# A change to a kernel

A Trainium2 kernel in Tile. Each change is traced through the code before it is run; then its result is given, and at the end why.

## The inputs

From the reference program:

~~~python
kernel_name = 'mk_gnn_preln_d1_gnn_r8_08bc4e'
_drawn_inputs = setup_inputs
def setup_inputs(seed: int=0):
    np.random.seed(seed)
    _w = jnp.asarray
    def _rec_inputs():
        import jax
        import jax.numpy as jnp
        _gk = jax.random.key(seed)
        x = -0.0003713 + 1 * jax.random.normal(jax.random.fold_in(_gk, 1), (12500, 128), jnp.float32)
        _s = jax.random.randint(jax.random.fold_in(_gk, 2), (200000,), 0, 12500, jnp.int32)
        _d = jax.random.randint(jax.random.fold_in(_gk, 3), (200000,), 0, 12500, jnp.int32)
        _loop = jnp.arange(12500, dtype=jnp.int32)
        src = jnp.concatenate([_s, _d, _loop])
        dst = jnp.concatenate([_d, _s, _loop])
        _o = jnp.argsort(dst, stable=True)
        src = src[_o]
        dst = dst[_o]
        edge_attr_48 = -4.21973e-05 + 0.999841 * jax.random.normal(jax.random.fold_in(_gk, 12), (412500, 48), jnp.float32)
        return (x, src, dst, edge_attr_48)
    x, src, dst, edge_attr_48 = _rec_inputs()
    def _L0_gnn_setup():
        import jax, jax.numpy as jnp
        import numpy as np
        N_NODES = 12500
        N_EDGES = 200000
        NODE_DIM = 128
        EDGE_DIM = 48
        GLOBAL_DIM = 64
        N_GRAPHS = 64
        HIDDEN = 256
        key = jax.random.key(seed)
        ks = jax.random.split(key, 9)
        nodes = jax.random.normal(ks[0], (N_NODES, NODE_DIM), dtype=jnp.float32)
        edges = jax.random.normal(ks[1], (N_EDGES, EDGE_DIM), dtype=jnp.float32)
        edge_index = jax.random.randint(ks[2], (2, N_EDGES), 0, N_NODES, dtype=jnp.int64)
        batch = jnp.sort(jax.random.randint(ks[3], (N_NODES,), 0, N_GRAPHS, dtype=jnp.int64))
        graph_globals = jax.random.normal(ks[4], (N_GRAPHS, GLOBAL_DIM), dtype=jnp.float32)
        in_dim = NODE_DIM + EDGE_DIM + GLOBAL_DIM
        s1 = 1.0 / np.sqrt(in_dim)
        s2 = 1.0 / np.sqrt(HIDDEN)
        W1 = jax.random.uniform(ks[5], (in_dim, HIDDEN), minval=-s1, maxval=s1, dtype=jnp.float32)
        b1 = jax.random.uniform(ks[6], (HIDDEN,), minval=-s1, maxval=s1, dtype=jnp.float32)
        W2 = jax.random.uniform(ks[7], (HIDDEN, NODE_DIM), minval=-s2, maxval=s2, dtype=jnp.float32)
        b2 = jax.random.uniform(ks[8], (NODE_DIM,), minval=-s2, maxval=s2, dtype=jnp.float32)
        return {'nodes': nodes, 'edges': edges, 'edge_index': edge_index, 'batch': batch, 'graph_globals': graph_globals, 'W1': W1, 'b1': b1, 'W2': W2, 'b2': b2}
    _L0_gnn_all = _L0_gnn_setup()
    _L0_gnn_in = {k: v for k, v in _L0_gnn_all.items() if k in ('graph_globals', 'W1', 'b1', 'W2', 'b2')}
    del _L0_gnn_all
    return {'x': x, 'src': src, 'dst': dst, 'edge_attr_48': edge_attr_48, 'L0_gnn_graph_globals': _L0_gnn_in['graph_globals'], 'L0_gnn_W1': _L0_gnn_in['W1'], 'L0_gnn_b1': _L0_gnn_in['b1'], 'L0_gnn_W2': _L0_gnn_in['W2'], 'L0_gnn_b2': _L0_gnn_in['b2']}
def setup_inputs(seed=0):
    import zlib
    import numpy as np
    out = dict(_drawn_inputs(seed))
    spreads = {}
    factors = {'L0_gnn_b1': 4.149}
    for name, (base, spread) in spreads.items():
        noise = np.random.default_rng([zlib.crc32(name.encode()), seed]).standard_normal(out[name].shape)
        drawn = base * np.exp(spread * noise) if base else spread * noise
        out[name] = jnp.asarray(drawn.astype(out[name].dtype))
    for name, factor in factors.items():
        out[name] = (out[name] * factor).astype(out[name].dtype)
    return out
~~~

## The kernel

This version passes the check below. Parts that the changes do not touch are left out, as marked.

~~~python
from contextlib import ExitStack
import concourse.bass as bass
import concourse.tile as tile
from concourse import mybir
from concourse.bass import ds
from concourse._compat import with_exitstack
F32 = mybir.dt.float32
I32 = mybir.dt.int32
AF = mybir.ActivationFunctionType
OP = mybir.AluOpType
AX = mybir.AxisListType
DVE = mybir.EngineType.DVE
LANDED = mybir.DependencyInfo(mybir.DependencyClass.Sync, mybir.DependencyReason.DATA)
PSUM = bass.MemoryType.PSUM
P = 128
EPS = 1e-5
@with_exitstack
def kernel_body(
# ... lines 19 to 21 left out
    dst: bass.AP,
    edge_attr: bass.AP,
    graph_globals: bass.AP,
    W1: bass.AP,
    b1: bass.AP,
    W2: bass.AP,
    b2: bass.AP,
    out: bass.AP,
):
    nc = tc.nc
    N, D = x.shape
    E, DE = edge_attr.shape
    G = graph_globals.shape[1]
    H = W1.shape[1]
# ... lines 36 to 64 stand in the diff
        return max(0, min(N - 1, centre(s) + SLACK))
    blocks = []
    n0 = 0
    if N % (4 * P):
        assert N % (4 * P) % 2 == 0 and N % (4 * P) <= 2 * P
        blocks.append((0, N % (4 * P) // 2, 2))
        n0 = N % (4 * P)
    while n0 < N:
        r = 4 if N - n0 > 4 * P else 2
        blocks.append((n0, P, r))
        n0 += r * P
    NBL = len(blocks)
    ready = [max(s for s in range(NS) if low(s) - BEFORE < a + m * r) for a, m, r in blocks]
    parts = [(0, 4 * CS)]
    while parts[-1][0] + parts[-1][1] < NCH:
        c0 = parts[-1][0] + parts[-1][1]
        parts.append((c0, min(P, NCH - c0)))
    const = ctx.enter_context(tc.tile_pool(name="const", bufs=1))
    rel = const.tile([P, NCH, T], F32)
    relt = const.tile([P, T], F32)
    aggT = const.tile([HI + DE, N + WG], F32)
    at_i = const.tile([1, NSP], I32)
    bad = const.tile([1, 1], I32)
    ident = const.tile([P, P], F32)
# ... lines 89 to 92 left out
    overp = const.tile([P, 1], F32)
    w1h = const.tile([D, H], F32)
    w1a = const.tile([P, H], F32)
    w1u = const.tile([G, H], F32)
    w2 = const.tile([P, NH, D], F32)
    b1_sb = const.tile([P, NH], F32)
    u = const.tile([G, 1], F32)
    b2_sb = const.tile([P, D], F32)
    bias = const.tile([P, NH], F32)
    def load_edges(e, c, n):
# ... lines 103 to 109 stand in the diff
        k = m - m % 16
# ... lines 111 to 117 stand in the diff
        mp = fast.enter_context(tc.tile_pool(name="mlp", bufs=2))
        ps_agg = fast.enter_context(tc.tile_pool(name="ps_agg", bufs=2, space=PSUM))
        ps_p = fast.enter_context(tc.tile_pool(name="ps_p", bufs=2, space=PSUM))
        ps_t = fast.enter_context(tc.tile_pool(name="ps_t", bufs=1, space=PSUM))
# ... lines 122 to 128 stand in the diff
        devc = one.tile([1, NSP], F32)
        pos = one.tile([P, NS, 2], F32)
        wcol = one.tile([P, 2], F32)
        wi = one.tile([P, 1], I32)
        perm = one.tile([P, CH, P // CH], F32)
        quarter = one.tile([P, CH], F32)
        same_c = one.tile([P, CH, W], F32)
        same_h = one.tile([P, P // CH], F32)
        NSB = 3
        sums = [one.tile([P, 2, P], F32, name=f"sums{i}") for i in range(NSB)]
        edges, onehots, places, banks_s, banks_p = ({} for _ in range(5))
        xs, scale, shift, xbs, ht, hids, pos_o, outs, banks, dsts = ({} for _ in range(10))
        def load_dst(i):
            c0, rows = parts[i]
            di = dp.tile([P, CE], I32, name="di")
            now = nc.sync.dma_start(di[:rows], dst[c0 * CE:(c0 + rows) * CE].rearrange("(c e) -> c e", e=CE))
            if i > 1:
                few(now)
            dsts[i] = di
# ... lines 148 to 194 stand in the diff
        def spread_dst(i, h):
            c0, rows = parts[i]
# ... lines 197 to 209 stand in the diff
            c0, rows = parts[i]
            outside(dsts[i][0][:rows], rows, CE, 4 * i)
            n, s0 = rows // CS, c0 // CS
            outside(pos[:, s0:s0 + n].rearrange("p s h -> p (s h)"), P, 2 * n, 4 * i + 2, overp)
        flight = []
        def few(now):
            if len(flight) == FLIGHT:
# ... lines 217 to 226 stand in the diff
                nc.vector.tensor_tensor(
                    oh[:k, a:b], iota[:k, None, :W].to_broadcast([k, b - a, W]),
                    r[:, :, None].to_broadcast([k, b - a, W]), OP.is_equal)
# ... lines 230 to 237 stand in the diff
            else:
# ... lines 239 to 262 stand in the diff
                                    pos[:, s, :, None].to_broadcast([P, 2, WP]), OP.is_equal)
            places[s] = po
# ... lines 265 to 282 stand in the diff
            xv = xt.rearrange("p r d -> p (r d)")[:, :r * D]
            for p0, p1 in by_rows(m):
                now = nc.sync.dma_start(xv[p0:p1], rows_of(x, a + p0 * r, p1 - p0, r))
            if j > 1:
                few(now)
            xs[j] = xt
        def stats(j):
            a, m, r = blocks[j]
            st = mp.tile([P, 4, 6], F32, name="st")
            mv = mp.tile([P, 4, 2], F32, name="mv", bufs=3)
# ... lines 293 to 297 left out
        def root(j):
            a, m, r = blocks[j]
            st, mv = scale[j]
            sc = mp.tile([P, 4], F32, name="sc4", bufs=3)
            nc.scalar.activation(sc[:m, :r], mv[:m, :r, 1], AF.Sqrt, bias=eps[:m])
            scale[j] = sc, mv
        def factors(j):
            a, m, r = blocks[j]
            sc, mv = scale[j]
            sh = mp.tile([P, 4], F32, name="sh4", bufs=3)
            nc.vector.reciprocal(sc[:m, :r], sc[:m, :r])
            nc.vector.scalar_tensor_tensor(sh[:m, :r], mv[:m, :r, 0], -1.0, sc[:m, :r], OP.mult, OP.mult)
            scale[j], shift[j] = sc, sh
        def plus_b2(j):
            a, m, r = blocks[j]
            xb = mp.tile([P, 4, D], F32, name="xb", bufs=4)
            nc.gpsimd.tensor_tensor(xb[:m, :r], xs[j][:m, :r], b2_sb[:m, None, :].to_broadcast([m, r, D]), OP.add)
            xbs[j] = xb
        def normal(j):
            a, m, r = blocks[j]
            xn = mp.tile([P, 4, D], F32, name="xn")
# ... lines 319 to 322 left out
        def turn(j):
            a, m, r = blocks[j]
            pt = ps_t.tile([P, 512], F32, name="pt")
            for q in range(r):
                nc.tensor.transpose(pt[:, q * m:(q + 1) * m], ht[j][:m, q], ident[:m, :m])
            ht[j] = pt
        def keep(j):
            a, m, r = blocks[j]
            hT = mp.tile([P, 4 * P], F32, name="hT")
            nc.scalar.copy(hT[:, :m * r].rearrange("d (p r) -> d r p", r=r),
                           ht[j][:, :m * r].rearrange("d (r p) -> d r p", r=r))
            ht[j] = hT
        def bank_is_shared(j):
            return blocks[j][1] * blocks[j][2] <= 256 and j < NBL - 1
        def bank(j, h):
# ... lines 338 to 344 stand in the diff
            n, small, ph = bank(j, h)
            nc.tensor.matmul(ph, w1h[:, h * P:(h + 1) * P], ht[j][:, :n], start=(h == 0 or not small),
                             stop=False, skip_group_check=True)
            hids[j, h] = ph
        def first_a(j):
            a, m, r = blocks[j]
            n = m * r
            for q in range(0, n, 256):
                w = min(256, n - q)
                for h in range(NH):
                    c = BEFORE + a + q
                    k = slice(0, DE) if bank_is_shared(j) else slice(HI * h, HI * h + DE)
                    nc.tensor.matmul(hids[j, h][:, q:q + w], w1a[k, h * P:(h + 1) * P], aggT[k, c:c + w],
                                     start=False, stop=True, skip_group_check=True)
        def relu(j):
            a, m, r = blocks[j]
            hids[j] = mp.tile([P, NH, 4, P], F32, name="hid")
            for h in range(NH):
                to, ph = hids[j][:, h, :r, :m], hids.pop((j, h)).rearrange("h (p r) -> h r p", r=r)
                if h and j >= NBL - 2:
                    nc.vector.tensor_scalar(to, ph, bias[:, h:h + 1], 0.0, OP.add, OP.max)
                else:
                    nc.scalar.activation(to, ph, AF.Relu, bias=bias[:, h:h + 1])
        def second(j, q0):
            a, m, r = blocks[j]
            if q0 == 0:
                pool, name = (ps_p, "pp") if j == NBL - 1 else (ps_o, "po")
                pos_o[j] = pool.tile([P, 512], F32, name=name).rearrange("p (r d) -> p r d", r=4)
            for q in range(q0, q0 + 2):
                for h in range(NH):
                    nc.tensor.matmul(pos_o[j][:m, q], hids[j][:, h, q, :m], w2[:, h], start=(h == 0), stop=(h == NH - 1))
        def result(j):
            a, m, r = blocks[j]
            ot = mp.tile([P, 4, D], F32, name="ot", bufs=3)
            nc.vector.tensor_tensor(ot[:m, :r], pos_o[j][:m, :r], xbs[j][:m, :r], OP.add)
            outs[j] = ot
        def store(j):
            a, m, r = blocks[j]
            ov = outs[j].rearrange("p r d -> p (r d)")[:, :r * D]
            queue = nc.gpsimd if j < NBL - 2 else nc.sync
            for p0, p1 in by_rows(m):
                queue.dma_start(rows_of(out, a + p0 * r, p1 - p0, r), ov[p0:p1])
        def load_weights():
            nc.gpsimd.dma_start(w1h, W1[0:D])
            nc.gpsimd.dma_start(w1a[0:DE], W1[D:D + DE])
            nc.gpsimd.dma_start(w1a[HI:K2], W1[D:D + DE])
            nc.gpsimd.dma_start(w1u, W1[D + DE:D + DE + G])
            with nc.allow_non_contiguous_dma(reason="a few hundred numbers, once"):
                nc.gpsimd.dma_start(b1_sb, b1.rearrange("(a p) -> p a", p=P))
                nc.gpsimd.dma_start(u, graph_globals[0:1].rearrange("a g -> g a"))
            nc.gpsimd.dma_start(w2, W2.rearrange("(a p) d -> p a d", p=P))
            nc.gpsimd.dma_start(b2_sb, b2[None, :].to_broadcast([P, D]))
        def bias_of_globals():
            pv = ps_o.tile([P, 512], F32, name="po")
            for h in range(NH):
                nc.tensor.matmul(pv[:, h:h + 1], w1u[:, h * P:(h + 1) * P], u, start=True, stop=True)
            nc.vector.tensor_tensor(bias, pv[:, :NH], b1_sb, OP.add)
        def deviation():
# ... lines 403 to 425 stand in the diff
        def verdict():
# ... lines 427 to 436 stand in the diff
            nc.vector.memset(perm, 0.0)
            nc.vector.memset(ones, 1.0)
            nc.gpsimd.affine_select(out=ident, in_=ident, compare_op=OP.not_equal, fill=1.0, base=0,
                                    pattern=[[-1, P]], channel_multiplier=1)
            nc.gpsimd.iota(iota, pattern=[[1, P]], base=0, channel_multiplier=0,
                           allow_small_or_imprecise_dtypes=True)
            nc.gpsimd.affine_select(out=perm, in_=perm, compare_op=OP.not_equal, fill=1.0, base=0,
                                    pattern=[[-1, CH], [-CH, P // CH]], channel_multiplier=1)
# ... lines 445 to 451 stand in the diff
                nc.gpsimd.memset(etail, 0.0)
                nc.gpsimd.memset(relt, -1.0)
            def zero(i):
                nc.gpsimd.memset(aggT[:, i * zw:min((i + 1) * zw, aggT.shape[1])], 0.0)
            zero(0)
            nc.vector.memset(eps, EPS)
            nc.vector.memset(over, float(1 - W))
            nc.vector.memset(overp, float(1 - WP))
            nc.vector.memset(chk, 0.0)
            warm = one.tile([P, 1], F32)
            nc.scalar.activation(warm, eps, AF.Sqrt, bias=eps)
            def spare():
                ph = ps_h.tile([P, 512], F32, name="ph")
                nc.tensor.matmul(ph, ones, iota[:, None, :].to_broadcast([P, 4, P]), start=True, stop=True)
# ... lines 466 to 470 left out
            nc.vector.tensor_reduce(quarter, perm, AX.X, OP.add)
            nc.vector.tensor_copy(same_c, quarter[:, :, None].to_broadcast([P, CH, W]))
            nc.vector.tensor_reduce(same_h, perm.rearrange("k c a -> k a c"), AX.X, OP.add)
            nc.vector.tensor_single_scalar(wi, wi, W - 1, OP.bitwise_and)
            nc.vector.tensor_scalar(wcol[:, 0:1], wi, float(SECOND), None, OP.add)
            nc.vector.tensor_copy(wcol[:, 1:2], wi)
            own_and_ref(0)
            for t in sums:
# ... lines 479 to 481 left out
            load_dst(1)
            load_x(0)
# ... lines 484 to 486 left out
            load(2, 1)
            load_x(1)
            for s in range(3, AHEAD):
                load(s, 0)
                load(s, 1)
            onehot(0)
            onehot(1)
            load_weights()
            todo = {}
            def at(k, f, *a):
# ... lines 497 to 520 stand in the diff
            for j in range(NW):
                r = blocks[j][2]
# ... lines 523 to 539 stand in the diff
                at(k - 4, factors, j)
                at(k - 4, plus_b2, j)
                at(k - 2, normal, j)
            at(where["a", 0] - 2, bias_of_globals)
            taken = {where["turn", j] for j in range(NBL)}
            def apart(k, f, *a):
                while k - 1 in taken or k in taken or k + 1 in taken:
                    k -= 1
                taken.add(k)
                at(k, f, *a)
                return k
            at(0, shift_dst, 1)
            at(2, spread_dst, 1, 0)
            at(2, spread_dst, 1, 1)
            at(2, middles, 0)
            at(4, own_and_ref, 1)
            at(6, middles, 1)
            at(10, check_dst, 0)
            at(12, check_dst, 1)
# ... lines 559 to 586 stand in the diff
                if s < LATE:
                    for p in now:
                        place(p)
                if s > 0 and s + AHEAD - 1 < NS:
                    load(s + AHEAD - 1, 0)
                    load(s + AHEAD - 1, 1)
                for f, a in todo.pop(2 * s, []):
                    f(*a)
                if s < LATE:
                    for p in now:
                        add(p)
                for f, a in todo.pop(2 * s + 1, []):
                    f(*a)
                if s >= LATE:
                    for p in now:
                        place(p)
                        add(p)
                aggregate(s, 0)
                aggregate(s, 1)
                keep_sums(s)
                if s == 1:
                    place_columns(0)
                if s > 0:
# ... lines 610 to 629 stand in the diff
    isbad = nc.values_load(bad[0:1, 0:1], min_val=0, max_val=1,
                           skip_runtime_bounds_check_because="clamped to 0..1 on the chip")
    with tc.If(isbad >= 1):
        WA = HI
        BA = 100
        assert N % BA == 0
        with tc.tile_pool(name="any", bufs=1) as ap, tc.tile_pool(
            name="ps_any", bufs=1, space=PSUM
        ) as pp:
            lo_row = ap.tile([1, NCH + 1], I32, name="lo_row")
            hi_row = ap.tile([1, NCH + 1], I32, name="hi_row")
            nc.gpsimd.memset(aggT, 0.0)
            def limits(df, rows, c0):
                sp = ap.tile([P, 2], F32, name="sp")
                nc.vector.tensor_reduce(sp[:rows, 0:1], df, AX.X, OP.min)
                nc.vector.tensor_reduce(sp[:rows, 1:2], df, AX.X, OP.max)
                nc.vector.tensor_scalar(sp[:rows], sp[:rows], 0.0, float(N - 1), OP.max, OP.min)
                for s, row in ((0, lo_row), (1, hi_row)):
                    pr = pp.tile([1, P], F32, name="pr")
                    nc.tensor.transpose(pr[:, :rows], sp[:rows, s:s + 1], ident[:rows, :rows])
                    nc.vector.tensor_copy(row[:, c0:c0 + rows], pr[:, :rows])
                return sp
            for c0 in range(0, NCH, P):
                rows = min(P, NCH - c0)
                di = ap.tile([P, CE], I32, name="di2")
                nc.sync.dma_start(di[:rows], dst[c0 * CE:(c0 + rows) * CE].rearrange("(c e) -> c e", e=CE))
                df = ap.tile([P, CE], F32, name="df2")
                nc.vector.tensor_copy(df[:rows], di[:rows])
                sp = limits(df[:rows], rows, c0)
                nc.vector.tensor_scalar(df[:rows], df[:rows], sp[:rows, 0:1], None, OP.subtract)
                dv = df.rearrange("c (p t) -> c t p", t=T)
                for t in range(T):
                    pt = pp.tile([P, P], F32, name="pt2")
                    nc.tensor.transpose(pt[:, :rows], dv[:rows, t, :], ident[:rows, :rows])
                    nc.scalar.copy(rel[:, c0:c0 + rows, t], pt[:, :rows])
            ta = NCH * CE
            d1 = ap.tile([1, TAIL], I32, name="d1")
            nc.sync.dma_start(d1, dst[None, ta:E])
            f1 = ap.tile([1, TAIL], F32, name="f1")
# ... lines 669 to 677 stand in the diff
                                         skip_runtime_bounds_check_because="clamped to 0..N-1 on the chip")
                          for row in (lo_row, hi_row)]
                r = ap.tile([P, T], F32, name="r")
                nc.vector.tensor_scalar(r[:k], r_view, float(WA), None, OP.add)
                with tc.For_i(lo, hi + 1, WA) as at:
                    at = nc.s_assert_within(at, 0, N - 1, skip_runtime_bounds_check_because="at most hi")
                    nc.vector.tensor_scalar(r[:k], r[:k], float(-WA), None, OP.add)
                    oh = ap.tile([P, T, WA], F32, name="oh2")
                    nc.vector.tensor_tensor(oh[:k], iota[:k, None, :WA].to_broadcast([k, T, WA]),
                                            r[:k, :, None].to_broadcast([k, T, WA]), OP.is_equal)
                    ps = pp.tile([DE, WA], F32, name="ps2")
                    for t in range(T):
                        nc.tensor.matmul(ps, e[:k, t * DE:(t + 1) * DE], oh[:k, t, :],
                                         start=(t == 0), stop=(t == T - 1))
                    to = aggT[:DE, ds(at + BEFORE, WA)]
                    nc.vector.tensor_tensor(to, to, ps, OP.add)
            with tc.For_i(0, NCH, 1) as c:
                e = ap.tile([P, T * DE], F32, name="e2")
# ... lines 696 to 701 stand in the diff
                xt = ap.tile([P, D], F32, name="xt2")
                nc.sync.dma_start(xt[:BA], x[ds(a, BA)])
                st = ap.tile([P, 6], F32, name="st2")
                mv = ap.tile([P, 2], F32, name="mv2")
                sc = ap.tile([P, 1], F32, name="sc2")
                sh = ap.tile([P, 1], F32, name="sh2")
                nc.vector.bn_stats(st[:BA], xt[:BA])
                nc.vector.bn_aggr(mv[:BA], st[:BA])
                nc.scalar.activation(sc[:BA], mv[:BA, 1:2], AF.Sqrt, bias=eps[:BA])
                nc.vector.reciprocal(sc[:BA], sc[:BA])
                nc.vector.scalar_tensor_tensor(sh[:BA], mv[:BA, 0:1], -1.0, sc[:BA], OP.mult, OP.mult)
                xn = ap.tile([P, D], F32, name="xn2")
                nc.scalar.activation(xn[:BA], xt[:BA], AF.Relu, bias=sh[:BA], scale=sc[:BA])
                pt = pp.tile([P, P], F32, name="pt2")
                nc.tensor.transpose(pt[:, :BA], xn[:BA], ident[:BA, :BA])
                hT = ap.tile([P, BA], F32, name="hT2")
                nc.scalar.copy(hT, pt[:, :BA])
                ag = ap.tile([P, BA], F32, name="ag2")
                nc.vector.tensor_copy(ag[:DE], aggT[:DE, ds(a + BEFORE, BA)])
                hid = ap.tile([P, NH, BA], F32, name="hid2")
                for h in range(NH):
                    ph = pp.tile([P, BA], F32, name="ph2")
                    nc.tensor.matmul(ph, w1h[:, h * P:(h + 1) * P], hT, start=True, stop=False)
                    nc.tensor.matmul(ph, w1a[:DE, h * P:(h + 1) * P], ag[:DE], start=False, stop=True)
                    nc.scalar.activation(hid[:, h], ph, AF.Relu, bias=bias[:, h:h + 1])
                po = pp.tile([P, D], F32, name="po2")
                for h in range(NH):
                    nc.tensor.matmul(po[:BA], hid[:, h], w2[:, h], start=(h == 0), stop=(h == NH - 1))
                ot = ap.tile([P, D], F32, name="ot2")
                nc.vector.tensor_tensor(ot[:BA], po[:BA], xt[:BA], OP.add)
                nc.vector.tensor_tensor(ot[:BA], ot[:BA], b2_sb[:BA], OP.add)
                nc.sync.dma_start(out[ds(a, BA)], ot[:BA])
_INS = ["x", "dst", "edge_attr_48", "L0_gnn_graph_globals", "L0_gnn_W1", "L0_gnn_b1", "L0_gnn_W2", "L0_gnn_b2"]
_OUTS = [((12500, 128), "float32")]
def kernel(**inputs):
# ... lines 737 to 743 left out
    for name in _INS:
        a = _np.ascontiguousarray(inputs[name])
        arrays[f"in_{name}_dram"] = a
        args.append(nc.dram_tensor(f"in_{name}_dram", a.shape, _mybir.dt.from_np(a.dtype), kind="ExternalInput").ap())
    for i, (shape, dtype) in enumerate(_OUTS):
        dt = _mybir.dt.from_np(_np.dtype(dtype))
        args.append(nc.dram_tensor(f"out_{i}_dram", shape, dt, kind="ExternalOutput").ap())
# ... lines 751 to 755 left out
~~~

## The check

Each version is built for the chip and then run in the instruction-level simulator with its race detector on. The run must end, and the outputs must be finite and agree with the reference within bounds. A version can fail by a data race, a semaphore race, a deadlock, NaN or inf, wrong values, a read of memory that it has not written, or a refusal by the build. The simulator fills memory that was never written with NaN and refuses most reads of bytes that still belong to an earlier tile. Tile gives a tile its slot at its first write; tiles of one tag take their slots in the order in which the code first writes them, while other ready work may be reordered; a deadlock over slots is found when the kernel is built.

## Change 1, to the kernel above

~~~diff
--- before.py
+++ after.py
@@ -36,29 +36,30 @@
     NH = H // P
     HI = 64
     K2 = HI + DE
-    T = 6
+    T = 7
     CE = P * T
     W = 32
     CH = P // W
     CS = 2 * CH
     ES = CS * CE
-    BEFORE, SECOND, WP = 118, 102, 116
+    BEFORE = SECOND = 118
+    WP = P
     WG = SECOND + WP
     NCH = E // CE
     NSF = NCH // CS
     TAIL = E - NCH * CE
     NS = NSF + 1
-    assert NCH == NSF * CS + 1 and TAIL % T == 0 and 0 < TAIL
-    TP = TAIL // T
-    PER = 11
+    assert NCH == NSF * CS + CH and 0 < TAIL
+    TT = next(t for t in range(1, T + 1) if TAIL % t == 0 and TAIL // t <= P)
+    TP = TAIL // TT
+    PER = 5
     SPAN = ES * N * PER // E
     EACH = -(-SPAN // PER)
     NSP = -(-NS // PER) * PER
-    HALF = (2 * CH + 1) * CE * N // (2 * E)
-    LAST = (2 * NCH - 1) * CE * N // (2 * E)
+    HALF = CH * CE * N // E
     SLACK = 47
     def centre(s):
-        return SPAN * (s // PER) + EACH * (s % PER) + HALF if s < NSF else LAST
+        return SPAN * (s // PER) + EACH * (s % PER) + HALF
     def low(s):
         return max(0, min(N - 1, centre(s) - SLACK))
     def high(s):
@@ -103,7 +104,7 @@
         return nc.sync.dma_start(
             e[:, :n], edge_attr[c * CE:(c + n) * CE].rearrange("(c p t) d -> p c (t d)", p=P, t=T))
     def load_tail(e):
-        nc.sync.dma_start(e[:TP], edge_attr[NCH * CE:E].rearrange("(p t) d -> p (t d)", t=T))
+        nc.sync.dma_start(e[:TP, :TT * DE], edge_attr[NCH * CE:E].rearrange("(p t) d -> p (t d)", t=TT))
     def rows_of(ap, a, m, r):
         return ap[a:a + m * r].rearrange("(p r) d -> p (r d)", r=r)
     def by_rows(m):
@@ -111,7 +112,7 @@
         return [(0, k)] + ([(k, m)] if k < m else [])
     fast = ExitStack()
     with fast:
-        ep = fast.enter_context(tc.tile_pool(name="edges", bufs=22))
+        ep = fast.enter_context(tc.tile_pool(name="edges", bufs=18))
         ohp = fast.enter_context(tc.tile_pool(name="oh", bufs=3))
         dp = fast.enter_context(tc.tile_pool(name="dst", bufs=2))
         xp = fast.enter_context(tc.tile_pool(name="x", bufs=5))
@@ -122,7 +123,7 @@
         ps_h = fast.enter_context(tc.tile_pool(name="ps_h", bufs=2, space=PSUM))
         ps_o = fast.enter_context(tc.tile_pool(name="ps_o", bufs=1, space=PSUM))
         one = fast.enter_context(tc.tile_pool(name="once", bufs=1))
-        NCK = 4 * len(parts) + 2
+        NCK = 4 * len(parts) + 4
         chk = one.tile([P, NCK + 1], F32)
         cen = one.tile([1, NSP], F32)
         dev = one.tile([1, NSP], F32)
@@ -148,47 +149,46 @@
         def shift_dst(i):
             c0, rows = parts[i]
             di = dsts[i]
-            sub = dp.tile([P, 1], F32, name="sub")
-            mid = dp.tile([P, 1], F32, name="mid")
-            nc.vector.tensor_scalar(sub[:rows], di[:rows, CE // 2:CE // 2 + 1], float(-W // 2), None, OP.add)
+            first = dp.tile([P, 1], F32, name="first")
+            nc.vector.tensor_copy(first[:rows], di[:rows, 0:1])
             df = dp.tile([P, CE], F32, name="df")
-            nc.vector.tensor_scalar(df[:rows], di[:rows], sub[:rows], None, OP.subtract)
-            nc.vector.tensor_scalar(mid[:rows], sub[:rows], float(W // 2), None, OP.add)
-            dsts[i] = df, mid
+            nc.vector.tensor_scalar(df[:rows], di[:rows], first[:rows], None, OP.subtract)
+            dsts[i] = df, first
         def own_and_ref(i):
             n, rows = parts[i][1] // CS, parts[i][1]
-            df, mid = dsts[i]
+            df, first = dsts[i]
+            m = rows // CH
             a = dp.tile([P, P // CH], F32, name="own")
-            nc.vector.tensor_scalar(a[:rows, :2 * n], same_h[:rows, :2 * n], mid[:rows], None, OP.mult)
+            nc.vector.tensor_scalar(a[:rows, :m], same_h[:rows, :m], first[:rows], None, OP.mult)
             b = dp.tile([P, P // CS, 2], F32, name="ref")
             nc.vector.tensor_scalar(
                 b[:rows, :n], perm[:rows, 0].rearrange("k (s h) -> k s h", h=2)[:, :n, 1:2].to_broadcast([rows, n, 2]),
-                mid[:rows], -1.0, OP.mult, OP.mult)
-            dsts[i] = df, mid, a, b
+                first[:rows], -1.0, OP.mult, OP.mult)
+            dsts[i] = df, first, a, b
         def middles(i):
             c0, rows = parts[i]
             n = rows // CS
             s0 = c0 // CS
-            _, mid, a, b = dsts[i]
+            _, first, a, b = dsts[i]
+            m = rows // CH
             pt = ps_t.tile([P, 512], F32, name="pt") if i else ps_o.tile([P, 512], F32, name="po")
-            nc.tensor.matmul(pt[:, :2 * n], same_c[:rows].rearrange("k c w -> k (c w)"), a[:rows, :2 * n],
+            nc.tensor.matmul(pt[:, :m], same_c[:rows].rearrange("k c w -> k (c w)"), a[:rows, :m],
                              start=True, stop=False, skip_group_check=True)
             nc.tensor.matmul(pt[:, :2 * n], ones[:rows], b[:rows, :n].rearrange("k s h -> k (s h)"),
                              start=False, stop=True, skip_group_check=True)
             row = P
-            nc.tensor.matmul(pt[0:1, row:row + n], mid[:rows],
+            nc.tensor.matmul(pt[0:1, row:row + n], first[:rows],
                              perm[:rows, 0].rearrange("k (s h) -> k s h", h=2)[:, :n, 1], start=False, stop=True,
                              skip_group_check=True)
-            m = n
-            if i == len(parts) - 1:
-                nc.tensor.matmul(pt[0:1, row + n:row + n + 1], mid[:rows], perm[:rows, 0, 2 * n:2 * n + 1],
-                                 start=False, stop=True, skip_group_check=True)
-                m = n + 1
             nc.vector.tensor_tensor(pos[:, s0:s0 + n], pt[:, :2 * n].rearrange("p (s h) -> p s h", h=2),
                                     wcol[:, None, :].to_broadcast([P, n, 2]), OP.add)
-            r = slice(s0, s0 + m)
+            if m > 2 * n:
+                nc.vector.tensor_tensor(pos[:, NSF, 0:1], pt[:, 2 * n:m], wcol[:, 0:1], OP.add)
+            put_at(slice(s0, s0 + n), pt[0:1, row:row + n])
+        def put_at(r, nodes):
+            m = r.stop - r.start
             mf = dp.tile([1, P], F32, name="mf")
-            nc.vector.tensor_tensor(dev[:, r], pt[0:1, row:row + m], cen[:, r], OP.subtract)
+            nc.vector.tensor_tensor(dev[:, r], nodes, cen[:, r], OP.subtract)
             nc.vector.tensor_scalar(devc[:, r], dev[:, r], float(-SLACK), float(SLACK), OP.max, OP.min)
             nc.vector.tensor_tensor(mf[:, :m], devc[:, r], cen[:, r], OP.add)
             nc.vector.tensor_scalar(at_i[:, r], mf[:, :m], 0.0, float(N - 1), OP.max, OP.min)
@@ -197,13 +197,14 @@
             dv = dsts[i][0].rearrange("c (p t) -> c t p", t=T)
             pool, name = ((ps_o, "po"), (ps_h, "ph"))[i] if h and i < 2 else (ps_t, "pt")
             pt = pool.tile([P, 512], F32, name=name)
-            for t in range(3):
-                nc.tensor.transpose(pt[:, t * rows:(t + 1) * rows], dv[:rows, 3 * h + t, :], ident[:rows, :rows])
+            t0, n = ((0, 4), (4, T - 4))[h]
+            for t in range(n):
+                nc.tensor.transpose(pt[:, t * rows:(t + 1) * rows], dv[:rows, t0 + t, :], ident[:rows, :rows])
             nc.scalar.copy(
-                rel[:, c0:c0 + rows, 3 * h:3 * h + 3].rearrange("p c t -> p t c"),
-                pt[:, :3 * rows].rearrange("p (t c) -> p t c", t=3))
+                rel[:, c0:c0 + rows, t0:t0 + n].rearrange("p c t -> p t c"),
+                pt[:, :n * rows].rearrange("p (t c) -> p t c", t=n))
         def outside(v, n, m, col, most=over):
-            sc = mp.tile([P, CE], F32, name="sc")
+            sc = mp.tile([P, CE], F32, name="sc", bufs=1)
             nc.scalar.activation(sc[:n, :m], v, AF.Relu, scale=-1.0, accum_out=chk[:n, col:col + 1])
             nc.scalar.activation(sc[:n, :m], v, AF.Relu, bias=most[:n], accum_out=chk[:n, col + 1:col + 2])
         def check_dst(i):
@@ -217,10 +218,13 @@
                 tc.add_manual_dep(now.ins, flight.pop(0).ins.name, LANDED, reason="few loads under way")
             flight.append(now)
         def load(s, h):
-            for c in range(CH * h, CH * (h + 1), 2) if s < NSF else range(2 * h, 2, 2):
+            if s == NSF and h:
+                edges[s].append(etail)
+                return
+            for c in range(CH * h, CH * (h + 1), 2):
                 e = ep.tile([P, 2, T * DE], F32, name="e")
-                few(load_edges(e, s * CS + c, 2 if s < NSF else 1))
-                edges.setdefault(s, []).extend([e[:, 0], e[:, 1] if s < NSF else etail])
+                few(load_edges(e, s * CS + c, 2))
+                edges.setdefault(s, []).extend([e[:, 0], e[:, 1]])
         def onehot(s):
             oh = ohp.tile([P, CS * T, W], F32, name="oh")
             def compare(k, a, b, r):
@@ -230,8 +234,8 @@
             def chunks(a, b):
                 compare(P, a * T, b * T, rel[:, s * CS + a:s * CS + b, :].rearrange("p c t -> p (c t)"))
             if s == NSF:
-                chunks(0, 1)
-                compare(P, T, 2 * T, relt)
+                chunks(0, CH)
+                compare(P, CH * T, CH * T + TT, relt[:, :TT])
             elif s < 2:
                 chunks(0, CH)
                 chunks(CH, CS)
@@ -239,24 +243,21 @@
                 chunks(0, CS)
             onehots[s] = oh
         def aggregate(s, h):
-            whole = s < NSF
+            left = s == NSF and h
             if h == 0:
                 banks_s[s] = ps_agg.tile([P, 512], F32, name="ps")[:, :2 * DE].rearrange("p (h f) -> p h f", h=2)
-                if not whole:
-                    return
             ps, es, oh = banks_s[s], edges[s], onehots[s]
-            for t in range(T):
-                for q in range(CH) if whole else range(2):
-                    c = CH * h + q if whole else q
+            for t in range(TT if left else T):
+                for q in range(1 if left else CH):
+                    c = CH * h + q
                     nc.tensor.matmul(
                         ps[W * q:W * (q + 1), h], oh[:, c * T + t], es[c][:, t * DE:(t + 1) * DE],
-                        start=(t == 0 and (h == 0 or not whole)), stop=(t == T - 1), skip_group_check=True)
+                        start=(t == 0 and h == 0), stop=(t == (TT if left else T) - 1), skip_group_check=True)
         def keep_sums(s):
-            h = slice(0, 2) if s < NSF else slice(1, 2)
-            k = P if s < NSF else 2 * W
-            to = sums[s % NSB].rearrange("p h (u f) -> p h u f", u=2)[:k, h, :, :DE]
             ps = banks_s.pop(s)
-            nc.scalar.copy(to, ps[:k, h, None, :].to_broadcast([k, h.stop - h.start, 2, DE]))
+            for k, h in ((P, slice(0, 2)),) if s < NSF else ((P, slice(0, 1)), (W, slice(1, 2))):
+                to = sums[s % NSB].rearrange("p h (u f) -> p h u f", u=2)[:k, h, :, :DE]
+                nc.scalar.copy(to, ps[:k, h, None, :].to_broadcast([k, h.stop - h.start, 2, DE]))
         def place_columns(s):
             po = ohp.tile([P, 2, WP], F32, name="place")
             nc.vector.tensor_tensor(po, iota[:, None, :WP].to_broadcast([P, 2, WP]),
@@ -265,18 +266,16 @@
         def place(s):
             banks_p[s] = pp = ps_p.tile([P, 512], F32, name="pp")
             po = places.pop(s)
-            whole = s < NSF
-            k = P if whole else 2 * W
-            for h in range(2) if whole else (1,):
+            for h in range(2):
+                k = W if s == NSF and h else P
                 nc.tensor.matmul(pp[:HI + DE, SECOND * h:SECOND * h + WP], sums[s % NSB][:k, h, :HI + DE], po[:k, h],
-                                 start=(h == 0 or not whole), stop=(h == 1), skip_group_check=True)
+                                 start=(h == 0), stop=(h == 1), skip_group_check=True)
         def add(s):
             _, v = nc.values_load_multi_w_load_instructions(
                 at_i[0:1, s:s + 1], engines=[DVE], min_val=low(s), max_val=high(s),
                 skip_runtime_bounds_check_because="clamped to these on the chip")
-            a = 0 if s < NSF else SECOND
-            to = aggT[:, ds(v[0] + a, WG - a)]
-            nc.vector.tensor_tensor(to, to, banks_p.pop(s)[:HI + DE, a:WG], OP.add)
+            to = aggT[:, ds(v[0], WG)]
+            nc.vector.tensor_tensor(to, to, banks_p.pop(s)[:HI + DE, :WG], OP.add)
         def load_x(j):
             a, m, r = blocks[j]
             xt = xp.tile([P, 4, D], F32, name="xt")
@@ -338,7 +337,7 @@
             n = blocks[j][1] * blocks[j][2]
             small = bank_is_shared(j)
             if h == 0 or not small:
-                pool, name = (ps_t, "pt") if j == NBL - 2 else (ps_h, "ph")
+                pool, name = (ps_agg, "ps") if j == NBL - 2 else (ps_h, "ph")
                 banks[j] = pool.tile([P, 512], F32, name=name)
             return n, small, banks[j][:, 256 * h * small:256 * h * small + n]
         def first_h(j, h):
@@ -403,23 +402,24 @@
             nc.vector.tensor_tensor(dev[:, :NS], dev[:, :NS], devc[:, :NS], OP.subtract)
             nc.vector.tensor_tensor(devc[:, :NS], dev[:, :NS], dev[:, :NS], OP.mult)
             nc.vector.tensor_reduce(chk[0:1, NCK:NCK + 1], devc[:, :NS], AX.X, OP.max)
-        tail_di = one.tile([P, T], I32)
+        tail_di = one.tile([P, TT], I32)
         tail_md = one.tile([P, 1], I32)
         etail = one.tile([P, T * DE], F32)
         def load_tail_dst():
             ta = NCH * CE
-            at = ta - CE // 2
             load_tail(etail)
-            with nc.allow_non_contiguous_dma(reason="84 numbers, once"):
-                nc.sync.dma_start(tail_di[:TP], dst[ta:E].rearrange("(p t) -> p t", t=T))
-                nc.sync.dma_start(tail_md[:TP], dst[None, at:at + 1].to_broadcast([TP, 1]))
+            with nc.allow_non_contiguous_dma(reason="some hundred numbers, once"):
+                nc.sync.dma_start(tail_di[:TP], dst[ta:E].rearrange("(p t) -> p t", t=TT))
+                nc.sync.dma_start(tail_md, dst[None, ta:ta + 1].to_broadcast([P, 1]))
         def tail_dst():
-            sub = one.tile([P, 1], F32)
-            nc.vector.tensor_scalar(sub[:TP], tail_md[:TP], float(-W // 4), None, OP.add)
-            nc.vector.tensor_scalar(relt[:TP], tail_di[:TP], sub[:TP], None, OP.subtract)
-            outside(relt[:TP], TP, T, 4 * len(parts))
-            nc.vector.tensor_copy(pos[:, NSF], wcol[:, 1:2].to_broadcast([P, 2]))
-            nc.vector.tensor_scalar(pos[W:2 * W, NSF], pos[W:2 * W, NSF], float(W // 4), None, OP.add)
+            first = one.tile([P, 1], F32)
+            nc.vector.tensor_copy(first, tail_md)
+            nc.vector.tensor_scalar(relt[:TP, :TT], tail_di[:TP], first[:TP], None, OP.subtract)
+            outside(relt[:TP, :TT], TP, TT, 4 * len(parts))
+            nc.vector.tensor_scalar(pos[:, NSF, 0:1], pos[:, NSF, 0:1], first, None, OP.subtract)
+            nc.vector.tensor_copy(pos[:, NSF, 1:2], wcol[:, 1:2])
+            outside(pos[:, NSF], P, 2, 4 * len(parts) + 2, overp)
+            put_at(slice(NSF, NS), first[0:1])
         worst = one.tile([P, 1], F32)
         def worst_of_all():
             nc.vector.tensor_reduce(worst, chk, AX.X, OP.max)
@@ -427,10 +427,10 @@
             pv = ps_t.tile([P, 512], F32, name="pt")
             nc.tensor.matmul(pv[0:1, :1], worst, ones[:, 0:1], start=True, stop=True)
             nc.vector.tensor_scalar(bad, pv[0:1, :1], 0.0, 1.0, OP.max, OP.min)
-        AHEAD = 5
+        AHEAD = 4
         EARLY = 2
         FLIGHT = 5
-        LATE = NS - 8
+        LATE = NS - 7
         with tc.manual_schedule():
             load_dst(0)
             nc.vector.memset(ident, 0.0)
@@ -445,7 +445,6 @@
             nc.gpsimd.iota(wi, pattern=[[0, 1]], base=0, channel_multiplier=1)
             nc.gpsimd.iota(cen, pattern=[[SPAN, NSP // PER], [EACH, PER]], base=HALF, channel_multiplier=0,
                            allow_small_or_imprecise_dtypes=True)
-            nc.gpsimd.memset(cen[:, NSF:NS], float(LAST))
             ZN = 16
             zw = -(-aggT.shape[1] // ZN)
             def clear_tail():
@@ -497,24 +496,26 @@
                 todo.setdefault(max(0, k), []).append((f, a))
             def placed(s):
                 return min(s + 2, max(LATE, s + 1))
-            SHARE, LAST_SHARE = 1.05, 1.3
+            SHARE, LAST_SHARE = 1.25, 1.5
             NW = NBL - 2
             where, room = {}, {}
             def piece(name, j, k, us, *fs):
                 k = max(k, piece.last)
-                while room.setdefault(k, (SHARE if k < 2 * NS - 28 else LAST_SHARE) + min(0.5, room.get(k - 1, 0.0))) < us / 2:
+                while room.setdefault(k, (SHARE if k < 2 * NS - 24 else LAST_SHARE) + min(0.5, room.get(k - 1, 0.0))) < us / 2:
                     k += 1
                 room[k] -= us
                 piece.last = where[name, j] = k
                 for f, a in fs:
                     at(k, f, *a)
             piece.last = 0
+            def behind(name, j):
+                return where[name, j] // 2 * 2 + 2
             def turned(j):
                 k = 8 + 3 * j if j < 2 else 2 * placed(ready[j]) - 2
                 piece("turn", j, k, 0.16 * blocks[j][2], (turn, (j,)), (keep, (j,)))
             def hidden_x(j):
                 us = 0.22 * blocks[j][2]
-                piece("h0", j, where["turn", j] + 2, us, (first_h, (j, 0)))
+                piece("h0", j, behind("turn", j), us, (first_h, (j, 0)))
                 piece("h1", j, where["h0", j], us, (first_h, (j, 1)))
             turned(0)
             hidden_x(0)
@@ -523,17 +524,19 @@
                 piece("a", j, 2 * placed(ready[j]) + (4 if j == 0 else 2), 0.27 * r, (first_a, (j,)), (relu, (j,)))
                 if j + 1 < NW:
                     turned(j + 1)
-                for q in range(0, r, 2):
-                    piece("o", j, where["a", j] + 2, 0.9, (second, (j, q)))
+                for q in range(0, r, 2) if j + 1 < NW else ():
+                    piece("o", j, behind("a", j), 0.9, (second, (j, q)))
                 if j + 1 < NW:
                     hidden_x(j + 1)
-                at(where["o", j] + 1, result, j)
-                at(where["o", j] + 1, store, j)
-            where["turn", NBL - 2], where["turn", NBL - 1] = where["turn", NW - 1] + 2, where["turn", NW - 1] + 4
+                    at(where["o", j] + 1, result, j)
+                    at(where["o", j] + 1, store, j)
+            for j in (NBL - 2, NBL - 1):
+                where["turn", j] = behind("turn", j - 1)
+            assert where["a", NW - 1] < 2 * NS and where["turn", NBL - 1] < 2 * NS
             for j in range(NBL):
                 k = where["turn", j]
                 if j > 1:
-                    at(k - 20, load_x, j)
+                    at(k - 17, load_x, j)
                 near = j < 2
                 at(k - (6 if near else 8), stats, j)
                 at(k - (4 if near else 6), root, j)
@@ -559,28 +562,26 @@
             for k in range(1, 10, 2):
                 at(k, spare)
             for i in range(2, len(parts)):
-                need = 2 * (parts[i][0] // CS)
+                need = 2 * (parts[i][0] // CS - (4 if i == len(parts) - 1 else 0))
                 k = apart(need - 4, middles, i)
                 at(k + 2, check_dst, i)
                 k = apart(k - 1, spread_dst, i, 1)
                 k = apart(k - 1, spread_dst, i, 0)
                 at(k - 2, own_and_ref, i)
                 at(k - 4, shift_dst, i)
-                at(k - 16, load_dst, i)
-            at(2 * (NS - 44), clear_tail)
-            at(2 * (NS - 40), load_tail_dst)
-            at(2 * (NS - 20), tail_dst)
-            at(2 * (NS - 10), deviation)
-            at(2 * (NS - 9), worst_of_all)
-            apart(2 * (NS - 7), verdict)
+                at(k - 14, load_dst, i)
+            at(2 * (NS - 38), clear_tail)
+            at(2 * (NS - 34), load_tail_dst)
+            at(2 * (NS - 10), tail_dst)
+            at(2 * (NS - 8), deviation)
+            at(2 * (NS - 7), worst_of_all)
+            apart(2 * (NS - 5), verdict)
             for i in range(1, ZN):
                 at(2 * (min(s for s in range(NS) if high(s) + WG > i * zw) - 2), zero, i)
             x1, x2 = NBL - 2, NBL - 1
             for j in (x1, x2):
                 at(where["turn", j], turn, j)
                 at(where["turn", j], keep, j)
-            for h in range(NH):
-                at(where["turn", x2] + 2, first_h, x1, h)
             assert placed(ready[x1]) < NS
             for s in range(NS):
                 now = [p for p in range(NS) if placed(p) == s]
@@ -610,20 +611,26 @@
                     place_columns(s)
                 if s + EARLY < NS:
                     onehot(s + EARLY)
+            first_h(x1, 0)
+            first_h(x1, 1)
             first_h(x2, 0)
             first_h(x2, 1)
+            place(NS - 1)
+            add(NS - 1)
             for k in sorted(todo):
                 for f, a in todo.pop(k):
                     f(*a)
+            second(NW - 1, 0)
             first_a(x1)
             relu(x1)
-            place(NS - 1)
-            add(NS - 1)
+            first_a(x2)
+            relu(x2)
+            second(NW - 1, 2)
+            result(NW - 1)
+            store(NW - 1)
             second(x1, 0)
             result(x1)
             store(x1)
-            first_a(x2)
-            relu(x2)
             second(x2, 0)
             result(x2)
             store(x2)
@@ -669,9 +676,10 @@
             nc.vector.tensor_copy(f1, d1)
             sp = limits(f1, 1, NCH)
             nc.vector.tensor_scalar(f1, f1, sp[0:1, 0:1], None, OP.subtract)
-            for t in range(T):
+            nc.vector.memset(relt, -1.0)
+            for t in range(TT):
                 pt = pp.tile([P, P], F32, name="pt2")
-                nc.tensor.transpose(pt[:TP, :1], f1.rearrange("c (p t) -> c t p", t=T)[:, t, :], ident[:1, :1])
+                nc.tensor.transpose(pt[:TP, :1], f1.rearrange("c (p t) -> c t p", t=TT)[:, t, :], ident[:1, :1])
                 nc.scalar.copy(relt[:TP, t:t + 1], pt[:TP, :1])
             def windows(e, r_view, c, k):
                 lo, hi = [nc.values_load(row[0:1, c], min_val=0, max_val=N - 1,
@@ -696,6 +704,7 @@
                 nc.sync.dma_start(e, edge_attr[ds(c * CE, CE)].rearrange("(p t) d -> p (t d)", t=T))
                 windows(e, rel[:, ds(c, 1), :].rearrange("p c t -> p (c t)"), ds(c, 1), P)
             e = ap.tile([P, T * DE], F32, name="e3")
+            nc.vector.memset(e, 0.0)
             load_tail(e)
             windows(e, relt[:TP], slice(NCH, NCH + 1), TP)
             with tc.For_i(0, N, BA) as a:
~~~

### Trace

1. The diff in order.
 - Constants: T 6→7, new TT/TP, BEFORE=SECOND=118, WP=128, PER=5, HALF; LAST is dropped.
 - `load_tail`: TT edges per partition.
 - Pool `edges` 22→18 buffers; NCK = 4*parts+4.
 - `shift_dst`, `own_and_ref`, `middles`: tag `first` replaces `sub`/`mid`; new `put_at`; the NSF column of `pos`.
 - `spread_dst`: split 4+3. `sc` gets bufs=1.
 - `load`, `onehot`, `aggregate`, `keep_sums`, `place`, `add`: the last step now has four chunks plus the tail.
 - `bank`: block NBL-2 uses `ps_agg`.
 - Tail tiles, `tail_dst`, `worst_of_all`/`verdict` neighbourhood; AHEAD 4, LATE NS-7.
 - `cen` memset removed; schedule constants, `behind`, timings of `tail_dst`, `deviation`, `worst_of_all`, `verdict`; ending reordered.
 - Fallback: relt and e3 memsets, TT.

2. Sizes. CE=896, NCH=412500//896=460=57*8+4, so NSF=57, NS=58. TAIL=412500-412160=340; t=1,2 give 340 and 170 partitions, 3 does not divide, so TT=4, TP=85. SPAN=1086, EACH=218, NSP=60, HALF=108. centre(57)=11946+436+108=12490, against the expected tail start 412160/33≈12489.7. The removed `cen` memset leaves no gap: the iota over 12*5=60 entries writes entry 57 as 12490.

3. Does the last part fill `pos[:, 57]`? parts are (0,32), (32,128), (160,128), (288,128), (416,44). For i=4: n=5, m=11. `same_c` times `a[:, :11]` with start=True writes columns 0..10; column 10 holds the firsts of chunks 456..459, and `if m > 2 * n` writes its sum with `wcol[:, 0:1]` to `pos[:, NSF, 0:1]`. `tail_dst` then subtracts the tail's first node and writes `pos[:, NSF, 1:2]`. Both halves are written. chk columns 20..23 fit beside column 24.

4. Tail operands. `edges[57]` gets four chunks and then `etail`, so es[4] is the tail. The one-hot slots 28..31 come from `relt[:, :TT]`. Partitions 85..127 of etail are 0 and of relt are -1 through `clear_tail`. The tail matmul writes partitions 0..31 of h=1 only; `keep_sums` reads `(W, slice(1, 2))` and `place` uses k=W. No unwritten partition is read.

5. Accumulation bits. In `aggregate`, start is true at t=0, h=0 for each quadrant q; h=1 finds its columns clear and overwrites, as the Trainium skill's PSUM page states for a matmul without first_mm. In `place`, h=0 covers columns 0..127 and h=1 covers 118..245: the ten shared columns add, the rest overwrite. `add` reads 246 columns, all written; the last start is at most 12499, and 12499+246 lies within N+246.

6. The schedule decides when the helpers run. Blocks: 12500%512=212, so block 0 is (0,106,2), blocks 1..23 have r=4, and 24, 25 have r=2; NBL=26, NW=24. With g(s)=1086*(s//5)+218*(s%5), ready[j] is the last s with g(s) < end+57. This gives ready[17..23] = 41, 43, 46, 48, 50, 53, 55. LATE=51, so placed is 43, 45, 48, 50, 51, 54, 56. Requested turns for 18..23: 88, 94, 98, 100, 106, 110. Requested `a` for 17..23: 88, 92, 98, 102, 104, 110, 114.

7. Are the `apart` calls still in order after they move backwards? That needs the real turn keys from `piece`. Costs at r=4: turn .64, h .88 each, a 1.08, o .9 each. The preceding blocks finish h17 at key 86 (turn17 lands on 84 and both h pieces take 86), so key 87 is absent and key 88 begins at 1.25.
 - a17 at 88 leaves .17; turn18 needs .32, goes to 89 (1.42→.78). o17 twice at 90 (1.75→.85→-.05). h18 at 91 (1.20→.32) and 92 (1.82→.94).
 - a18 at 92 leaves -.14. turn19 at 94 (1.5→.86). o18 at 94 (-.04) and 95 (1.46→.56). h19 twice at 96 (2.0→1.12→.24).
 - a19 at 98 (1.5→.42); turn20 at 98 (-.22). o19 twice at 100 (.6, -.3). h20 at 101 (1.2→.32) and 102 (1.82→.94).
 - a20 at 102 leaves -.14. turn21 starts from piece.last=102, does not fit, lands at 103 (1.36→.72).
 - o20 twice at 104 (2.0→1.1→.2). h21 twice at 105 (1.7→.82→-.06). a21 does not fit at 105, lands at 106 (1.44→.36). turn22 at 106: .36 ≥ .32, so it stays at 106.

8. The later turns: o21 at 108, h22 at 109 and 110, a22 at 110, turn23 at 111 and a23 at 114. Turns 24 and 25 are 112 and 114. `assert where["a", NW - 1] < 2 * NS` holds, 114<116. So `taken` holds 89, 94, 98, 103, 106, 111, 112, 114 near the end.

9. Part 4: need=96, `apart(92)` sees 91, 92, 93 free and stays at 92; check at 94. Its spreads go to 87 and 82, own to 80, shift to 78. `tail_dst` at 96 follows `middles` at 92, and `deviation` at 100 finds all 58 entries of `dev` written. These are ordered.

10. Verdict: `apart(2 * (NS - 5), verdict)` starts at 106. 106 is taken. 105 has 106 as neighbour. 104 has 103. 103 is taken. 102 has 103 as k+1. 101 has 100, 101, 102, none taken. The verdict is therefore put at key 101.

11. `at(2 * (NS - 7), worst_of_all)` is key 102. The loop at s=50 pops 100 and 101; 102 is popped at s=51. Hence `verdict` issues `nc.tensor.matmul(pv[0:1, :1], worst, ones[:, 0:1], ...)` before `nc.vector.tensor_reduce(worst, chk, AX.X, OP.max)` exists in the stream. Could another write precede it? `worst = one.tile([P, 1], F32)` only declares it; the only printed writer is the reduce. A dependency on a later write cannot order an earlier read.

12. Remaining places, briefly. `first_h(x1, ...)` now takes a `ps_agg` tile after the loop, when the last `keep_sums` has issued and its bank can be released. The late `place(NS - 1)` comes before `first_a(x2)`, as its columns require. `e3` is memset before the load. None of these comes before the verdict.

13. The keys are computed from constants, so the inversion is the same on every run. The matmul in `verdict` reads 128 partitions of `worst` with no earlier writer; a wrong `bad` would only be a consequence. The expected first failure is the read of an unwritten tile.

Verdict before the run: it reads memory that it has not written, or goes out of bounds (chance of passing: 6 in 100).

### Result

The version read memory that it had not written, or went out of bounds.

~~~text
RuntimeError: Attempt to read data for sbuf tensor worst_127 (id: 42) accessed memory that's uninitialized
~~~

## Trying a fix

Steps 10 and 11 found this fault: the message's `worst_127` is the `worst` tile, read by `verdict` at key 101 before `worst_of_all` fills it at key 102. The repair must request a free key beyond 102; 108 is one.

~~~diff
--- before.py
+++ after.py
@@ -576,5 +576,5 @@
             at(2 * (NS - 8), deviation)
             at(2 * (NS - 7), worst_of_all)
-            apart(2 * (NS - 5), verdict)
+            apart(2 * (NS - 4), verdict)
             for i in range(1, ZN):
                 at(2 * (min(s for s in range(NS) if high(s) + WG > i * zw) - 2), zero, i)
~~~

Request 108 finds 107, 108 and 109 outside `taken`, so `apart` leaves `verdict` there, behind `worst_of_all` at 102 and before the loop ends at 115. Its `pt` tile falls between whole turn and keep pairs, so no slot stays held. No tile or byte is added. What remains is a second fault hidden behind this early read, perhaps in the reordered ending; the failing version did build, which argues against a deadlock over slots. Chance of passing: 87 in 100.

The patched version passed the check.

The run confirms that moving `verdict` alone clears the error; the patched version was not run on a chip. The patch cures the fault for these constants and gives up only the earlier keys for `verdict`. "Must request a free key beyond 102" is false: `worst_of_all` could move to key 100, behind `deviation`. `apart` still sees nothing of the writer's key, so another layout of turns could bring the inversion back.

## Why change 1 failed

An ordering derived from tracing cannot make a read follow a write traced later. The first kernel kept the same gap of four keys between the two requests, so the gap alone is no protection: how far back the keys in `taken` push `verdict` decides. A chip would be harmed too: `bad` would come from stale SBUF, not from `chk`, so the guard that chooses the fallback means nothing. What the output would then be is not run.

The trace in hindsight. The real cause was reached, and steps 10 and 11 decided it. The room arithmetic of steps 7 and 8, recounted from h17 twice at 86, gives turns 89, 94, 98, 103, 106, 111, 112 and 114; step 7 stated the h17 start without deriving it. The message settles that `worst` had no earlier writer. The patched version, which changes only the key requested for `verdict`, leaves the layouts of steps 3 to 5 and the ending of step 12 as they were and passes the simulator check.

To carry over. When a retimed schedule places a reader through a helper that may move it to an earlier key and its writer at a fixed key, compute the key finally chosen and compare it with the writer's, rather than comparing the two requested keys.
